# A change to a kernel

A Trainium2 kernel in raw Bass. Each change is traced through the code before it is run; then its result is given, and at the end why.

## The inputs

From the reference program:

~~~python
kernel_name = 'mk_flamingo_gated_d2_seqx_r8_eec3c5'
~~~

The reference program's inputs, by name, type and shape:

~~~text
x: float32 [64, 64, 256]
ctx_2048: float32 [64, 64, 256]
mask_BxSx4224_bf0: bool [64, 64, 528]
g_xattn: float32 [2]
g_ffn: float32 [2]
L0_xattn_wq: float32 [256, 256]
L0_xattn_wk: float32 [256, 256]
L0_xattn_wv: float32 [256, 256]
L0_xattn_wo: float32 [256, 256]
L0_ffn_w1: float32 [682, 256]
L0_ffn_w3: float32 [682, 256]
L0_ffn_w2: float32 [256, 682]
L1_xattn_w: float32 [256]
L1_xattn_u: float32 [256]
L1_ffn_router_w: float32 [256, 8]
L1_ffn_shared_gate: float32 [256, 256]
L1_ffn_shared_up: float32 [256, 256]
L1_ffn_shared_down: float32 [256, 256]
L1_ffn_w_gate: float32 [8, 256, 128]
L1_ffn_w_up: float32 [8, 256, 128]
L1_ffn_w_down: float32 [8, 128, 256]
~~~

## The kernel

This version passes the check below. Parts that the changes do not touch are left out, as marked.

~~~python
from contextlib import ExitStack
import concourse.bass as bass
from concourse import mybir
ALU = mybir.AluOpType
ACT = mybir.ActivationFunctionType
AX = mybir.AxisListType
F32 = mybir.dt.float32
F32R = mybir.dt.float32r
P = 128
EPS = 1e-5
NEG = -1e38
TRANSIT = [
# ... lines 13 to 19 stand in the diff
CHUNKS = [("M", c) for c in range(10)] + [("A", c) for c in range(6)]
SUMS = [("M", "y"), ("A", "y")]
# ... lines 22 to 25 left out
        self.on = {s: not fixed or 0 <= i - lag < blocks for s, lag in LAG.items()}
# ... lines 27 to 29 left out
        self.last = fixed and i == blocks + 1
    def count(self, stage, per, k):
        if self.fixed:
            return (self.i - LAG[stage]) * per + k
        return self.i * per + (k - LAG[stage] * per)
    def shared(self, order, name, bank=None):
# ... lines 36 to 51 left out
def build(nc, x, ctx_in, g_xattn, g_ffn, wqT, wkT, wvT, woT, w1T, w3T, w2T, decay, bonus, router,
          s_gate, s_up, s_down, e_gate, e_up, e_down, out, comb_dram):
    B, S, D = x.shape
    HID = w1T.shape[1]
    E, _, F = e_gate.shape
    NT = 4
    TOK = NT * P
    NB = B * S // TOK
    NS = TOK // S
    KH = D // P
    HC = -(-HID // P)
    HR = HID - (HC - 1) * P
    HALF = P // 2
# ... lines 65 to 74 left out
    with ExitStack() as stack:
        def sb(name, shape, dt=F32):
            return stack.enter_context(nc.sbuf_tensor(name, shape, dt))
        def sem(name):
            return stack.enter_context(nc.semaphore(name))
# ... lines 80 to 82 left out
        sums = [stack.enter_context(nc.psum_tensor(f"sums{n}", [P, TOK], F32)) for n in range(2)]
        qkv_h = sb("qkv_h", [P, 3, KH, D], F32R)
        qkv_l = sb("qkv_l", [P, 3, KH, D], F32R)
        wo = sb("wo", [P, KH, D])
        w13 = sb("w13", [P, 2, KH, HC * P], F32R)
        w2 = sb("w2", [P, HC, D], F32R)
        gate_h = sb("gate_h", [P, KH, MC, P], F32R)
        gate_l = sb("gate_l", [P, KH, MC, P], F32R)
        up_h = sb("up_h", [P, KH, MC, P], F32R)
# ... lines 92 to 99 stand in the diff
        minus_one = sb("minus_one", [P, NT])
        eps_row = sb("eps_row", [P, NT])
        before = sb("before", [P, E, E])
# ... lines 103 to 140 left out
        wk = sb("wk", [P, KH * 7 * wide])
# ... lines 142 to 149 left out
        def flat(h, c):
            return wk_parts[:, h, c, :]
        def seqs(h, c, first):
            return flat(h, c).rearrange("p (b s) -> p b s", b=NS)[:, :, first:first + S]
        OMAX, A2, E2, EV, DELTA, EA, EE = range(7)
        late = sb("late", [P, 3 * NT * D])
        x3, out_row = (late[:, n * NT * D:(n + 1) * NT * D].rearrange("p (t d) -> p t d", t=NT) for n in range(2))
        comb_sb = late[:, 2 * NT * D:].rearrange("p (a n) -> p a n", a=2)
# ... lines 158 to 173 stand in the diff
        consts_in, wo_in, route_in = sem("consts_in"), sem("wo_in"), sem("route_in")
        qkv_in = [sem(f"{name}_in") for name in ("wq", "wk", "wv")]
        tern_in, gate_in, up_in, down_in = sem("tern_in"), sem("gate_in"), sem("up_in"), sem("down_in")
        ident_zero, consts_set, gains_set, scan_zero, scan_set = (
            sem("ident_zero"), sem("consts_set"), sem("gains_set"), sem("scan_zero"), sem("scan_set"))
# ... lines 179 to 184 stand in the diff
        bn_done = {"A": sem("bn_done_a"), "W": sem("bn_done_w")}
        bn_seen = sem("bn_seen")
        mv_done = {"A": sem("mv_done_a"), "W": sem("mv_done_w")}
        var_done = {"A": sem("var_done_a"), "W": sem("var_done_w")}
        rstd_done = {"A": sem("rstd_done_a"), "W": sem("rstd_done_w")}
        shift_done = {"A": sem("shift_done_a"), "W": sem("shift_done_w")}
        z_done = {"A": sem("z_done_a"), "W": sem("z_done_w")}
        za_h_set, zm_h_set, smax_set, nsmax_set, rinv_set, rgain_set, vw_set = (
            sem("za_h_set"), sem("zm_h_set"), sem("smax_set"), sem("nsmax_set"), sem("rinv_set"), sem("rgain_set"), sem("vw_set"))
        omax_set, a2arg_set, e2arg_set, delta_set, clamp_set = (
            sem("omax_set"), sem("a2arg_set"), sem("e2arg_set"), sem("delta_set"), sem("clamp_set"))
        a2_set, e2_set, ea_set, ee_set, ev_set, scans_done, eev_set = (
            sem("a2_set"), sem("e2_set"), sem("ea_set"), sem("ee_set"), sem("ev_set"), sem("scans_done"), sem("eev_set"))
        ap_set, aq_set, num_set, den_set, dinv_set, yw_set = (
            sem("ap_set"), sem("aq_set"), sem("num_set"), sem("den_set"), sem("dinv_set"), sem("yw_set"))
        lmax_set, pexp_set, route_chain, combine_set, combT_out = (
            sem("lmax_set"), sem("pexp_set"), sem("route_chain"), sem("combine_set"), sem("combT_out"))
        rows_kept = sem("rows_kept")
        comb_in = [sem(f"comb_in{n}") for n in range(2)]
        up_full, tanh_done, gated_one, gated, weighted, hid_h_set, hid_l_set, down_done, sums_free = (
            sem("up_full"), sem("tanh_done"), sem("gated_one"), sem("gated"), sem("weighted"), sem("hid_h_set"),
            sem("hid_l_set"), sem("down_done"), sem("sums_free"))
        def bank_of(use):
            return TRANSIT.index(use) % 2
        def wait_full(eng, t, stage, name):
            n = bank_of((stage, name))
            eng.wait_ge(t_full[n], t.shared(TRANSIT, (stage, name), n))
            return transit[n]
        def wait_taken(eng, t, stage, *names, claims=None):
            last = {bank_of((stage, name)): name for name in names}
            for n, name in last.items():
                if claims is None or n != bank_of(claims):
                    eng.wait_ge(t_free[n], t.shared(TRANSIT, (stage, name), n))
        def free_of(stage, name):
            return t_free[bank_of((stage, name))]
        def is_tail(chunk):
            return chunk == ("A", HC - 1)
        def hidden_rows(chunk):
            return HALF if is_tail(chunk) else P
        def chunk_no(t, chunk):
            return t.shared(CHUNKS, chunk)
# ... lines 226 to 246 left out
        raw_qkv = wk[:, 0:n_qkv]
        raw13 = wk[:, n_qkv:n_qkv + n13].rearrange("p (w k e) -> p w k e", w=2, k=KH)
        raw2 = wk[:, n_qkv + n13:n_qkv + n13 + n2].rearrange("p (c e) -> p c e", c=HC)
        raw_gate, raw_up = (wk[:, n_qkv + n * MW:n_qkv + (n + 1) * MW] for n in range(2))
        raw_down = late[:, 0:MW]
        assert MW <= n13 and n_qkv + 2 * MW <= KH * 7 * wide
# ... lines 253 to 262 stand in the diff
        }
# ... lines 264 to 270 stand in the diff
        def _(sp):
            def attention_weights():
                for n, w in enumerate((wqT, wkT, wvT)):
                    sp.dma_start(parts[f"w{'qkv'[n]}"][0].rearrange("p (k e) -> p k e", k=KH),
                                 w.rearrange("(k p) e -> p k e", p=P)).then_inc(qkv_in[n], 16)
            def other_weights():
                sp.dma_start(raw13[:, 0], w1T.rearrange("(k p) e -> p k e", p=P)).then_inc(tern_in, 16)
                sp.dma_start(raw13[:, 1], w3T.rearrange("(k p) e -> p k e", p=P)).then_inc(tern_in, 16)
                full = (HC - 1) * P
                sp.dma_start(raw2[:, 0:HC - 1], w2T[0:full].rearrange("(c p) e -> p c e", p=P)).then_inc(tern_in, 16)
                sp.wait_ge(pads_set, 2)
                sp.dma_start(raw2[0:HR, HC - 1], w2T[full:HID]).then_inc(tern_in, 16)
                sp.dma_start(decay_sb[:], decay.rearrange("(h p) -> p h", p=P), allow_slow_non_contiguous=True).then_inc(consts_in, 16)
                sp.dma_start(bonus_sb[:], bonus.rearrange("(h p) -> p h", p=P), allow_slow_non_contiguous=True).then_inc(consts_in, 16)
# ... lines 285 to 294 stand in the diff
                    for k in range(KH):
                        sp.dma_start(four[:, k, 0:SC], shared[k * P:(k + 1) * P].rearrange("p (c f) -> p c f", f=P)).then_inc(s, 16)
                        sp.dma_start(four[:, k, SC:MC], expert[:, k * P:(k + 1) * P].rearrange("e p f -> p e f")).then_inc(s, 16)
            def turn(t):
                first = t.fixed and t.i == 0
                if first:
                    sp.dma_start(xa[:], x_rows[0]).then_inc(x_in, 16)
                    attention_weights()
                if t.second:
                    sp.wait_ge(low_set, SPLITS["down"])
                    sp.dma_start(attention_rows(t), x_rows[t.i]).then_inc(x_in, 16)
                if t.on["A"]:
                    if not first:
                        sp.wait_ge(rstd_done["A"], t.count("A", 2, 0))
                    sp.dma_start(ctx_row, ctx_rows[t.i]).then_inc(ctx_row_in, 16)
                    sp.dma_start(vals[S:P, :, 0], ctx_seqs[t.i, 0]).then_inc(ctx_val_in, 16)
                    sp.dma_start(vals[0:S, :, 1], ctx_seqs[t.i, 1]).then_inc(ctx_val_in, 16)
                    if not first and not t.second:
                        sp.wait_ge(sums_free, t.before(SUMS))
                        sp.dma_start(xa[:], x_rows[t.i]).then_inc(x_in, 16)
                if first:
                    other_weights()
                if t.on["M"]:
                    wait_taken(sp, t, "M", "combT")
# ... lines 319 to 325 stand in the diff
                        if not t.fixed or n > 2:
                            sp.wait_ge(weighted, n - 2)
                        sp.dma_start(comb_sb[:, c % 2], comb_dram[c - SC].partition_broadcast(P)).then_inc(comb_in[c % 2], 16)
                    sp.wait_ge(sums_free, t.shared(SUMS, ("M", "y")))
                    sp.dma_start(out_rows[t.i - LAG["M"]], out_row[:]).then_inc(out_done, 16)
            turns(sp, turn, turn, turn, turn)
            sp.wait_ge(out_done, 16 * NB)
            sp.wait_ge(combT_out, 16 * NB)
        @block.tensor
        def _(pe):
            pe.wait_ge(consts_set, 2)
            def keep_clock(count):
                for _ in range(count):
                    nc.tensor.matmul(up_ps[1][:, 0:P], ones[:], ones[:], start=True, stop=True)
            def weights_split(name):
                pe.wait_ge(low_set, SPLITS[name])
            def abs_sums():
                pe.wait_ge(abs_set, 4)
                pe.wait_ge(abs_w2_set, 1)
                nc.tensor.matmul(gate_ps[0][:, 0:3], ones[:], abs_sum[:], start=True, stop=True).then_inc(abs_all, 1)
            def claim(t, stage, name):
                n = bank_of((stage, name))
                before_me = t.shared(TRANSIT, (stage, name), n) - 1
                if not t.fixed or before_me > 0:
                    pe.wait_ge(t_free[n], before_me)
                return transit[n], t_full[n]
            def turn_rows(t, stage, name, source, h):
                bank, full = claim(t, stage, name)
# ... lines 354 to 356 left out
            def split_product(o, lhs, rhs, first, final, group=True):
                (lh, ll), (rh, rl) = lhs, rhs
                pairs = [(lh, rh)] + ([(lh, rl)] if rl is not None else []) + ([(ll, rh)] if ll is not None else [])
                for n, (a, b) in enumerate(pairs):
                    last = nc.tensor.matmul(o, a, b, start=first and n == 0, stop=final and n == len(pairs) - 1,
                                            skip_group_check=not group)
                return last
# ... lines 364 to 371 left out
            def q_and_k(t):
                wait_taken(pe, t, "A", "z0T0", "z0T1", claims=("A", "q0"))
                for w, name in enumerate("qk"):
                    if t.fixed and t.i == 0:
                        weights_split(f"w{name}")
                    for m in range(KH):
                        bank, full = claim(t, "A", f"{name}{m}")
# ... lines 379 to 383 left out
            def values(t):
                if t.fixed and t.i == 0:
                    weights_split("wv")
                for pair in range(2):
                    bank, full = claim(t, "A", f"v{pair}")
                    for r in range(2):
                        rows_ = slice((2 * pair + r) * P, (2 * pair + r + 1) * P)
# ... lines 391 to 394 left out
            def scores(t):
                wait_taken(pe, t, "A", "k0", "k1", claims=("A", "scores"))
                bank, full = claim(t, "A", "scores")
# ... lines 398 to 404 left out
            def probs_T(t):
                wait_taken(pe, t, "A", "scores", claims=("A", "pT"))
                bank, full = claim(t, "A", "pT")
# ... lines 408 to 410 left out
            def attend(t):
                wait_taken(pe, t, "A", "v0", "v1", "pT", claims=("A", "oT0"))
                pe.wait_ge(ctx_val_in, t.count("A", 32, 32))
                for h in range(KH):
                    bank, full = claim(t, "A", f"oT{h}")
# ... lines 416 to 420 left out
                    last.then_inc(full, 1)
            def project(t):
                wait_taken(pe, t, "A", "oT0", "oT1", claims=("A", "wo0"))
                if t.fixed and t.i == 0:
                    pe.wait_ge(wo_in, 16)
                for pair in range(2):
                    bank, full = claim(t, "A", f"wo{pair}")
# ... lines 428 to 431 left out
                    last.then_inc(full, 1)
            def y_T(t):
                pe.wait_ge(yw_set, t.count("W", KH, KH))
                for pair in range(2):
                    bank, full = claim(t, "W", f"yT{pair}")
                    for r in range(2):
                        for h in range(KH):
                            last = nc.tensor.transpose(bank[:, r * D + h * P:r * D + (h + 1) * P],
                                                       vw[:, h, (2 * pair + r) * P:(2 * pair + r + 1) * P], ident[:])
                    last.then_inc(full, 1)
# ... lines 442 to 458 stand in the diff
                wait_back(pe, gated, t, chunk, 2)
                if stage == "M":
                    _, z_h, z_l = experts_in(t)
                    for ps, wh, wl in ((gate_ps, gate_h, gate_l), (up_ps, up_h, up_l)):
                        for k in range(KH):
                            last = split_product(ps[pos][:], (wh[:, k, c], wl[:, k, c]), (z_h[:, k], z_l[:, k]),
                                                 k == 0, k == KH - 1)
                else:
# ... lines 467 to 470 left out
                    cols = slice(c * P, (c + 1) * P)
                    for w, ps in enumerate((gate_ps,) if is_tail(chunk) else (gate_ps, up_ps)):
                        for k in range(KH):
                            last = split_product(ps[pos][:], (w13[:, w, k, cols], None), (za_h[:, k], za_l[:, k]),
                                                 k == 0, k == KH - 1)
                last.then_inc(up_full, 1)
# ... lines 477 to 485 stand in the diff
                final = c == (MC if stage == "M" else HC) - 1
                pe.wait_ge(hid_h_set, chunk_no(t, chunk))
                pe.wait_ge(hid_l_set, chunk_no(t, chunk))
                if c == 0:
# ... lines 490 to 501 stand in the diff
                w, m = t.on["W"], t.on["M"]
                def m_up(*chunks):
                    for c in chunks if m else ():
                        up(t, ("M", c))
# ... lines 506 to 575 left out
                if first:
                    z_T(t1, "A", "z0T", za_row, 1)
# ... lines 578 to 584 stand in the diff
                    up(t, ("A", c))
                    if c >= 2:
                        down(t, ("A", c - 2))
# ... lines 588 to 606 left out
                for c in range(3, HC - 1):
                    f_up(c)
                z_T(t, "W", "z3T", zw_row, 2)
# ... lines 610 to 616 stand in the diff
                    for c in chunks:
                        up(t, ("M", c))
                def m_down(*chunks):
                    for c in chunks:
                        down(t, ("M", c))
# ... lines 622 to 631 left out
                m_down(MC - 3)
                z_T(t, "W", "z3T", zw_row, 2)
# ... lines 634 to 639 stand in the diff
                    if c == 1:
                        combine_T(t)
                    if c >= 3:
                        down(t, ("M", c - 3))
# ... lines 644 to 647 left out
        def _(act):
            def high(name):
                act.wait_ge(*loaded[name])
                raw, high_part, _ = parts[name]
                nc.scalar.activation(high_part, raw, ACT.Copy).then_inc(high_set, 1)
# ... lines 653 to 658 left out
            def high_parts(t, stage, which, dst, done):
                for h in range(KH):
                    bank = wait_full(act, t, stage, f"{which}{h}")
                    nc.scalar.activation(dst[:, h], bank[:], ACT.Copy).then_inc(done, 1)
# ... lines 663 to 698 left out
            def softmax(t):
# ... lines 700 to 704 left out
                last.then_inc(free_of("A", "scores"), 1)
            def probs_T(t):
                bank = wait_full(act, t, "A", "pT")
                nc.scalar.activation(probsT, bank[:], ACT.Copy).then_inc(free_of("A", "pT"), 1)
            def attend(t):
                for h in range(KH):
                    bank = wait_full(act, t, "A", f"oT{h}")
                    nc.scalar.activation(qo[:, h], bank[:], ACT.Copy).then_inc(free_of("A", f"oT{h}"), 1)
            def k_wide(t):
                for h in range(KH):
                    bank = wait_full(act, t, "W", f"z2T{h}")
                    nc.scalar.activation(kw[:, h, :, 1:S1], bank[:].rearrange("p (b s) -> p b s", b=NS), ACT.Copy).then_inc(free_of("W", f"z2T{h}"), 1)
# ... lines 717 to 720 left out
                nc.scalar.activation(seqs(h, E2, 1), seqs(h, E2, 1), ACT.Exp).then_inc(e2_set, 1)
            def readouts(t, h):
# ... lines 723 to 730 stand in the diff
                pos = CHUNKS.index(chunk) % 2
                act.wait_ge(up_full, chunk_no(t, chunk))
                wait_back(act, hid_l_set, t, chunk, 2)
                n = hidden_rows(chunk)
                nc.scalar.activation(act_sb[0:n, pos], gate_ps[pos][0:n], ACT.Tanh,
# ... lines 736 to 742 stand in the diff
                if stage == "M" and c >= SC:
                    act.wait_ge(weighted, scaled_chunk(t, c))
                else:
                    act.wait_ge(gated, chunk_no(t, chunk))
                wait_back(act, down_done, t, chunk, 2)
                n = hidden_rows(chunk)
                nc.scalar.activation(hid_h[0:n, pos], act_sb[0:n, pos], ACT.Copy).then_inc(hid_h_set, 1)
            def turn(t):
# ... lines 751 to 789 left out
                if first:
                    act.wait_ge(tern_in, 64)
                    act.wait_ge(low_set, SPLITS["wv"])
                    nc.scalar.activation(spare2, raw2, ACT.Abs, accum_out=abs_sum[:, 2:3]).then_inc(abs_w2_set, 1)
# ... lines 794 to 797 left out
                m_chunk(5, high=False)
                probs_T(t)
                if w:
# ... lines 801 to 807 stand in the diff
                normalise(t, "A", 2, xa, za_row, rstd_a, shift_a)
                m_chunk(8)
                high_parts(t, "A", "z1T", za_h, za_h_set)
                if first:
                    high("gate")
# ... lines 813 to 827 left out
                    normalise(t1, "A", 1, attention_rows(t1), za_row, rstd_a, shift_a)
                if w:
# ... lines 830 to 835 stand in the diff
                if first:
                    high_parts(t1, "A", "z0T", za_h, za_h_set)
                if w:
                    route(t)
                keep_context(t)
            def second(t):
# ... lines 842 to 858 left out
                for c in range(1, HC):
                    if c == HC - 1:
                        high_parts(t, "W", "z3T", zm_h, zm_h_set)
                    squash(t, ("A", c))
# ... lines 863 to 868 stand in the diff
                keep_context(t)
            def closing(t):
# ... lines 871 to 888 left out
                squash(t, ("M", MC - 1))
                normalise(t, "W", 2, recurrence_out(t)[0], zw_row, rstd_w, shift_w)
# ... lines 891 to 896 stand in the diff
                    squash(t, ("M", c))
                    if c == 1:
# ... lines 899 to 903 left out
        @block.gpsimd
        def _(pool):
# ... lines 906 to 911 stand in the diff
            nc.gpsimd.memset(eps_row[:], EPS)
            nc.gpsimd.memset(ident[:], 0.0).then_inc(ident_zero, 1)
            nc.gpsimd.memset(before[:], 1.0).then_inc(ident_zero, 1)
            pool.wait_ge(ident_zero, 2)
            nc.gpsimd.affine_select(out=before[:], in_=before[:], compare_op=ALU.is_gt, fill=0.0, base=0,
                                    pattern=[[1, E], [-1, E]], channel_multiplier=0).then_inc(consts_set, 1)
            nc.gpsimd.affine_select(out=ident[:], in_=ident[:], compare_op=ALU.not_equal, fill=1.0, base=0,
                                    pattern=[[-1, P]], channel_multiplier=1).then_inc(consts_set, 1)
            def row_factors(t, stage, n, stats, nmean, var, rstd, shift):
                pool.wait_ge(mv_done[stage], t.count(stage, 2, n))
                nc.gpsimd.tensor_tensor(var[:], stats[:, :, 1], eps_row[:], ALU.add).then_inc(var_done[stage], 1)
# ... lines 923 to 926 left out
                nc.gpsimd.tensor_tensor(shift[:], nmean[:], rstd[:], ALU.mult).then_inc(shift_done[stage], 1)
            def inputs(t, h):
                pool.wait_ge(omax_set, t.count("W", KH, h + 1))
                nc.gpsimd.tensor_tensor(seqs(h, E2, 1), kw[:, h, :, 1:S1], seqs(h, OMAX, 1), ALU.subtract).then_inc(e2arg_set, 1)
            def weigh_inputs(t, h):
                pool.wait_ge(e2_set, t.count("W", KH, h + 1))
                pool.wait_ge(vw_set, t.count("W", 1, 1))
                nc.gpsimd.tensor_tensor(seqs(h, EV, 1), seqs(h, E2, 1), vw[:, h].rearrange("p (b s) -> p b s", b=NS),
                                        ALU.mult).then_inc(ev_set, 1)
            def weigh_now(t, h):
                pool.wait_ge(ee_set, t.count("W", KH, h + 1))
                pool.wait_ge(scans_done, t.count("W", 2 * KH, 2 * h + 2))
                nc.gpsimd.tensor_tensor(seqs(h, A2, 1), flat(h, EE)[:, 0:TOK].rearrange("p (b s) -> p b s", b=NS),
                                        vw[:, h].rearrange("p (b s) -> p b s", b=NS), ALU.mult).then_inc(eev_set, 1)
# ... lines 941 to 948 stand in the diff
                if c >= SC:
                    pool.wait_ge(gated, chunk_no(t, chunk))
                    pool.wait_ge(comb_in[c % 2], t.count("M", 8 * E, 16 * ((c - SC) // 2 + 1)))
                    nc.gpsimd.tensor_tensor(act_sb[:, pos], act_sb[:, pos], comb_sb[:, pos], ALU.mult).then_inc(weighted, 1)
            def turn(t):
# ... lines 954 to 987 left out
                m_low(7)
                m_weigh(8)
# ... lines 990 to 996 stand in the diff
                        row_factors(Turn(1, NB, True), "A", 1, mv_a, nmean_a, var_a, rstd_a, shift_a)
                    low_hidden(t, ("A", c))
            def second(t):
                row_factors(t, "W", 1, mv_w, nmean_w, var_w, rstd_w, shift_w)
                for step in (inputs, weigh_inputs, weigh_now):
                    for h in range(KH):
                        step(t, h)
                row_factors(t, "A", 2, mv_a, nmean_a, var_a, rstd_a, shift_a)
# ... lines 1005 to 1011 stand in the diff
                    low_hidden(t, ("M", c))
                def m_weigh(c):
# ... lines 1014 to 1047 left out
        def _(dve):
            def low(name):
                raw, high_part, low_part = parts[name]
                dve.wait_ge(high_set, SPLITS[name])
                nc.vector.tensor_tensor(low_part, raw, high_part.bitcast(F32), ALU.subtract).then_inc(low_set, 1)
# ... lines 1053 to 1066 left out
            def ternary_scales():
# ... lines 1068 to 1075 left out
                nc.vector.tensor_scalar(s_prod[:, 0:1], scales[:, 0:1], scales[:, 1:2], scales[:, 2:3], ALU.mult, ALU.mult).then_inc(tern_chain, 1)
# ... lines 1077 to 1085 left out
            def absolute_sums():
                dve.wait_ge(tern_in, 64)
                for w, (_, raw, spare) in enumerate(TERNARY[:2]):
                    if w:
                        dve.wait_ge(abs_set, 2 * w)
                    nc.vector.scalar_tensor_tensor(spare, raw, -1.0, raw, ALU.mult, ALU.max).then_inc(abs_set, 1)
                    dve.wait_ge(abs_set, 2 * w + 1)
                    nc.vector.tensor_reduce(abs_sum[:, w:w + 1], spare, AX.XY, ALU.add).then_inc(abs_set, 1)
            def ternary_weights():
                dve.wait_ge(abs_set, 4)
                dve.wait_ge(abs_w2_set, 1)
# ... lines 1097 to 1102 stand in the diff
                        last = nc.vector.scalar_tensor_tensor(place, raw[:, :, part], half_s[:, w:w + 1], below[:, :, part],
                                                              ALU.is_gt, ALU.subtract)
                    last.then_inc(tern_set, 1)
            def statistics(t, stage, n, rows_in, bn, mv):
# ... lines 1107 to 1112 left out
                dve.sem_inc(bn_seen, 1)
# ... lines 1114 to 1116 left out
            def low_parts(t, stage, which, high_part, low_part, done_high, n, per):
                for h in range(KH):
                    bank = wait_full(dve, t, stage, f"{which}{h}")
                    dve.wait_ge(done_high, t.count(stage, per, n + h + 1))
                    nc.vector.tensor_tensor(low_part[:, h], bank[:], high_part[:, h].bitcast(F32),
                                            ALU.subtract).then_inc(free_of(stage, f"{which}{h}"), 1)
            def row_max(t):
                bank = wait_full(dve, t, "A", "scores")
# ... lines 1125 to 1132 left out
            def add_attention(t):
                xa = attention_rows(t)
                dve.wait_ge(rgain_set, t.count("A", 1, 1))
                for pair in range(2):
# ... lines 1137 to 1141 left out
                    last.then_inc(free_of("A", f"wo{pair}"), 1)
            def add_sums(t, stage, gain, rows_in, rows_out):
                dve.wait_ge(down_done, chunk_no(t, (stage, (MC if stage == "M" else HC) - 1)))
# ... lines 1145 to 1153 left out
            def gate(t, chunk):
                pos = CHUNKS.index(chunk) % 2
                n = chunk_no(t, chunk)
                dve.wait_ge(tanh_done, n)
                mine = act_sb[0:hidden_rows(chunk), pos]
                ups = gate_ps[pos][HALF:P] if is_tail(chunk) else up_ps[pos][:]
# ... lines 1160 to 1165 stand in the diff
                    dve.wait_ge(combT_out, t.count("M", 16, 16))
                nc.vector.tensor_tensor_scan(flat(h, OMAX), decay_row[:, h].rearrange("p b s -> p (b s)"),
                                             kw[:, h].rearrange("p b s -> p (b s)"), NEG, ALU.add, ALU.max).then_inc(omax_set, 1)
            def exponents(t, h):
                dve.wait_ge(omax_set, t.count("W", KH, h + 1))
                nc.vector.scalar_tensor_tensor(seqs(h, A2, 1), seqs(h, OMAX, 0), decay_sb[:, h:h + 1], seqs(h, OMAX, 1),
                                               ALU.add, ALU.subtract).then_inc(a2arg_set, 1)
                nc.vector.scalar_tensor_tensor(flat(h, DELTA)[:, 0:TOK].rearrange("p (b s) -> p b s", b=NS), kw[:, h, :, 1:S1],
                                               bonus_sb[:, h:h + 1], seqs(h, OMAX, 0), ALU.add, ALU.subtract).then_inc(delta_set, 1)
            def clamps(t, h):
                dve.wait_ge(delta_set, t.count("W", KH, h + 1))
                nc.vector.tensor_scalar(flat(h, EA)[:, 0:TOK], flat(h, DELTA)[:, 0:TOK], 0.0, None, ALU.max).then_inc(clamp_set, 1)
                nc.vector.tensor_scalar(flat(h, EE)[:, 0:TOK], flat(h, DELTA)[:, 0:TOK], 0.0, None, ALU.min).then_inc(clamp_set, 1)
            def scans(t, h):
                dve.wait_ge(a2_set, t.count("W", KH, h + 1))
                dve.wait_ge(ev_set, t.count("W", KH, h + 1))
                nc.vector.tensor_tensor_scan(flat(h, EV), flat(h, A2), flat(h, EV), 0.0, ALU.mult, ALU.add).then_inc(scans_done, 1)
                nc.vector.tensor_tensor_scan(flat(h, E2), flat(h, A2), flat(h, E2), 0.0, ALU.mult, ALU.add).then_inc(scans_done, 1)
            def in_seqs(part):
                return part[:, 0:TOK].rearrange("p (b s) -> p b s", b=NS)
            def read_states(t, h):
                dve.wait_ge(ea_set, t.count("W", KH, h + 1))
                dve.wait_ge(scans_done, t.count("W", 2 * KH, 2 * h + 2))
                nc.vector.tensor_tensor(in_seqs(flat(h, DELTA)), in_seqs(flat(h, EA)), seqs(h, EV, 0), ALU.mult).then_inc(ap_set, 1)
                nc.vector.tensor_tensor(in_seqs(flat(h, EA)), in_seqs(flat(h, EA)), seqs(h, E2, 0), ALU.mult).then_inc(aq_set, 1)
            def add_now(t, h):
                dve.wait_ge(eev_set, t.count("W", KH, h + 1))
                dve.wait_ge(ap_set, t.count("W", KH, h + 1))
                nc.vector.tensor_tensor(in_seqs(flat(h, DELTA)), in_seqs(flat(h, DELTA)), seqs(h, A2, 1), ALU.add).then_inc(num_set, 1)
                dve.wait_ge(aq_set, t.count("W", KH, h + 1))
                nc.vector.tensor_tensor(flat(h, EE)[:, 0:TOK], flat(h, EA)[:, 0:TOK], flat(h, EE)[:, 0:TOK], ALU.add).then_inc(den_set, 1)
# ... lines 1197 to 1200 left out
            def quotient(t, h):
                dve.wait_ge(dinv_set, t.count("W", 2 * KH, 2 * h + 2))
                dve.wait_ge(num_set, t.count("W", KH, h + 1))
                nc.vector.tensor_tensor(vw[:, h], flat(h, DELTA)[:, 0:TOK], flat(h, EE)[:, 0:TOK], ALU.mult).then_inc(yw_set, 1)
            def add_recurrence(t):
                rows_out = recurrence_out(t)[0]
                for pair in range(2):
                    bank = wait_full(dve, t, "W", f"yT{pair}")
                    two = slice(2 * pair, 2 * pair + 2)
                    last = nc.vector.scalar_tensor_tensor(rows_out[:, two].rearrange("p r d -> p (r d)"), bank[:], gains[:, 1:2],
# ... lines 1211 to 1227 stand in the diff
                nc.vector.tensor_reduce(psum_e[:], pexp[:], AX.X, ALU.add)
                nc.vector.tensor_tensor(beats[:], other, mine, ALU.is_gt)
                chained(nc.vector.tensor_tensor(ties[:], other, mine, ALU.is_equal))
                chained(nc.vector.tensor_tensor(ties[:], ties[:], before[:].unsqueeze(1).broadcast_to([P, NT, E, E]), ALU.mult))
                chained(nc.vector.tensor_tensor(beats[:], beats[:], ties[:], ALU.add))
                nc.vector.reciprocal(pinv[:], psum_e[:])
                chained(nc.vector.tensor_reduce(ranks[:], beats[:], AX.X, ALU.add))
                chained(nc.vector.tensor_scalar(ranks[:], ranks[:], 1.5, None, ALU.is_lt))
# ... lines 1236 to 1242 stand in the diff
                def m_gate(c):
                    if m:
                        gate(t, ("M", c))
# ... lines 1246 to 1286 left out
                    quotient(t, 0)
                add_attention(t)
# ... lines 1289 to 1295 stand in the diff
                    read_states(t, 1)
                    add_now(t, 1)
# ... lines 1298 to 1319 left out
                for c in range(3 if first else 2, HC - 1):
                    gate(t, ("A", c))
# ... lines 1322 to 1327 stand in the diff
                    route(t)
                add_sums(t, "A", gain_f[:, 0:1], xa, x2)
            def second(t):
# ... lines 1331 to 1362 left out
                gate(t, ("A", 2))
                add_recurrence(t)
                wait_taken(dve, t, "W", "yT0", "yT1")
                statistics(t, "W", 2, x2, bn_w, mv_w)
                for c in range(3, HC - 1):
# ... lines 1368 to 1373 stand in the diff
                def m_gate(c):
                    gate(t, ("M", c))
                rows, z_h, z_l = recurrence_out(t)
# ... lines 1377 to 1438 left out
~~~

## The check

Each version is built for the chip and then run in the instruction-level simulator with its race detector on. The run must end, and the outputs must be finite and agree with the reference within bounds. A version can fail by a data race, a semaphore race, a deadlock, NaN or inf, wrong values, a read of memory that it has not written, or a refusal by the build. The simulator fills memory that was never written with NaN and refuses most reads of bytes that still belong to an earlier tile.

## Change 1, to the kernel above

~~~diff
--- before.py
+++ after.py
@@ -13,7 +13,7 @@
     ("A", "ctxT0"), ("A", "ctxT1"), ("M", "combT"), ("W", "z2T0"), ("W", "z2T1"), ("A", "z0T0"), ("A", "z0T1"),
     ("A", "q0"), ("A", "q1"), ("A", "k0"), ("A", "k1"), ("A", "v0"), ("A", "v1"), ("A", "scores"), ("A", "pT"),
     ("A", "oT0"), ("A", "oT1"), ("A", "wo0"), ("A", "wo1"), ("A", "z1T0"), ("A", "z1T1"), ("W", "yT0"), ("W", "yT1"),
-    ("W", "z3T0"), ("W", "z3T1"), ("W", "route"),
+    ("W", "z3T0"), ("W", "z3T1"), ("W", "route"), ("W", "logits"),
 ]
 SECOND = [("A", "z0T0"), ("A", "z0T1"), ("A", "q0"), ("A", "q1"), ("A", "k0"), ("A", "k1"), ("A", "v0"), ("A", "v1"),
           ("A", "ctxT0"), ("A", "ctxT1"), ("W", "z2T0"), ("W", "z2T1")] + TRANSIT[TRANSIT.index(("A", "scores")):]
@@ -92,8 +92,8 @@
         up_l = sb("up_l", [P, KH, MC, P], F32R)
         down_h = sb("down_h", [P, MC, D], F32R)
         down_l = sb("down_l", [P, MC, D], F32R)
-        route_w = sb("route_w", [P, KH, E])
-        route_hl = sb("route_hl", [P, KH, 2, E], F32R)
+        RW = P // NT
+        route_w = sb("route_w", [P, KH, RW])
         ident = sb("ident", [P, P])
         ones = sb("ones", [P, P])
         minus_half = sb("minus_half", [P, NT])
@@ -158,16 +158,15 @@
         assert 2 * TOK == NT * D and MC * D <= 3 * NT * D
         zm_h = sb("zm_h", [P, KH, TOK], F32R)
         zm_l = sb("zm_l", [P, KH, TOK], F32R)
-        logits = sb("logits", [P, NT, E])
         lmax = sb("lmax", [P, NT])
         pexp = sb("pexp", [P, NT, E])
         psum_e = sb("psum_e", [P, NT])
         pinv = sb("pinv", [P, NT])
-        rank = sb("rank", [P, NT])
         beats, ties = (flat(1, c)[:, 0:NT * E * E].rearrange("p (r e f) -> p r e f", r=NT, e=E) for c in (DELTA, EA))
         ranks = sb("ranks", [P, NT, E])
-        combine = sb("combine", [P, NT, E])
-        combT_sb = flat(0, OMAX)[0:E, 0:TOK]
+        combine = sb("combine", [P, E, NT])
+        combT_sb = flat(0, OMAX)[0:NT * E, 0:P]
+        logitsT = flat(1, OMAX)[:, 0:P]
         act_sb = sb("act_sb", [P, 2, TOK])
         hid_h = sb("hid_h", [P, 2, TOK], F32R)
         hid_l = sb("hid_l", [P, 2, TOK], F32R)
@@ -179,6 +178,7 @@
         abs_set, abs_w2_set, abs_all, tern_chain, tern_set = (
             sem("abs_set"), sem("abs_w2_set"), sem("abs_all"), sem("tern_chain"), sem("tern_set"))
         pads_set, high_set, low_set = sem("pads_set"), sem("high_set"), sem("low_set")
+        tail_in = sem("tail_in")
         x_in, ctx_row_in, ctx_val_in, out_done = sem("x_in"), sem("ctx_row_in"), sem("ctx_val_in"), sem("out_done")
         t_full = [sem(f"t_full{n}") for n in range(2)]
         t_free = [sem(f"t_free{n}") for n in range(2)]
@@ -253,10 +253,9 @@
         spare13 = wk[:, n_qkv + n13 + n2:n_qkv + n13 + n2 + KH * HID].rearrange("p (k e) -> p k e", k=KH)
         spare2 = wk[:, 0:n2].rearrange("p (c e) -> p c e", c=HC)
         assert n_qkv + n13 + n2 + KH * HID <= KH * 7 * wide and n2 <= n_qkv
-        SPLITS = {name: n + 1 for n, name in enumerate(("wq", "wk", "wv", "route", "down", "gate", "up"))}
+        SPLITS = {name: n + 1 for n, name in enumerate(("wq", "wk", "wv", "down", "gate", "up"))}
         flat4 = "p k c f -> p (k c f)"
         parts = {
-            "route": (route_w[:], route_hl[:, :, 0], route_hl[:, :, 1]),
             "gate": (raw_gate, gate_h[:].rearrange(flat4), gate_l[:].rearrange(flat4)),
             "up": (raw_up, up_h[:].rearrange(flat4), up_l[:].rearrange(flat4)),
             "down": (raw_down, down_h[:].rearrange("p c e -> p (c e)"), down_l[:].rearrange("p c e -> p (c e)")),
@@ -264,7 +263,7 @@
         for n, name in enumerate(("wq", "wk", "wv")):
             parts[name] = (raw_qkv[:, n * KH * D:(n + 1) * KH * D], qkv_h[:, n].rearrange("p k e -> p (k e)"),
                            qkv_l[:, n].rearrange("p k e -> p (k e)"))
-        loaded = {"wq": (qkv_in[0], 16), "wk": (qkv_in[1], 16), "wv": (qkv_in[2], 16), "route": (route_in, 16),
+        loaded = {"wq": (qkv_in[0], 16), "wk": (qkv_in[1], 16), "wv": (qkv_in[2], 16),
                   "gate": (gate_in, 32 * KH), "up": (up_in, 32 * KH), "down": (down_in, 32)}
         block = stack.enter_context(nc.Block())
         @block.sync
@@ -285,10 +284,12 @@
                 sp.dma_start(gains[:, 0:2], g_xattn.partition_broadcast(P)).then_inc(consts_in, 16)
                 sp.dma_start(gains[:, 2:4], g_ffn.partition_broadcast(P)).then_inc(consts_in, 16)
                 sp.dma_start(wo[:], woT.rearrange("(k p) e -> p k e", p=P)).then_inc(wo_in, 16)
-                sp.dma_start(route_w[:], router.rearrange("(k p) e -> p k e", p=P)).then_inc(route_in, 16)
+                sp.dma_start(route_w[:, :, 0:E], router.rearrange("(k p) e -> p k e", p=P)).then_inc(route_in, 16)
                 down = raw_down.rearrange("p (c e) -> p c e", c=MC)
                 sp.dma_start(down[:, 0:SC], s_down.rearrange("(c p) e -> p c e", p=P)).then_inc(down_in, 16)
                 sp.dma_start(down[:, SC:MC], e_down.rearrange("e f d -> f e d")).then_inc(down_in, 16)
+                sp.wait_ge(abs_w2_set, 1)
+                sp.dma_start(raw2[HALF:HALF + HR, HC - 1], w2T[full:HID]).then_inc(tail_in, 16)
                 for n, (raw, shared, expert, s) in enumerate(((raw_gate, s_gate, e_gate, gate_in), (raw_up, s_up, e_up, up_in))):
                     sp.wait_ge(tern_set, n + 2)
                     four = raw.rearrange("p (k c f) -> p k c f", k=KH, c=MC)
@@ -319,7 +320,7 @@
                     if not t.fixed or t.count("M", 1, 0) > 0:
                         for half in comb_in:
                             sp.wait_ge(half, t.count("M", 8 * E, 0))
-                    sp.dma_start(comb_dram, combT_sb).then_inc(combT_out, 16)
+                    sp.dma_start(comb_dram.rearrange("e (r n) -> (e r) n", r=NT), combT_sb).then_inc(combT_out, 16)
                     sp.wait_ge(combT_out, t.count("M", 16, 16))
                     for c in range(SC, MC):
                         n = scaled_chunk(t, c)
@@ -442,17 +443,19 @@
             def route(t):
                 wait_taken(pe, t, "W", "z3T0", "z3T1", claims=("W", "route"))
                 if t.fixed and t.i == LAG["W"]:
-                    weights_split("route")
+                    pe.wait_ge(route_in, 16)
                 bank, full = claim(t, "W", "route")
                 _, z_h, z_l = recurrence_out(t)
-                for r in range(NT):
-                    rows_ = slice(r * P, (r + 1) * P)
-                    for k in range(KH):
-                        nc.tensor.matmul(bank[:, 2 * r * E:2 * (r + 1) * E], z_h[:, k, rows_], route_hl[:, k].rearrange("p a e -> p (a e)"),
-                                         start=k == 0, stop=False)
-                        last = nc.tensor.matmul(bank[:, 2 * r * E:(2 * r + 1) * E], z_l[:, k, rows_], route_hl[:, k, 0],
-                                                start=False, stop=k == KH - 1)
+                for k in range(KH):
+                    for a, z in enumerate((z_h, z_l)):
+                        for r in range(NT):
+                            last = nc.tensor.matmul(bank[r * RW:(r + 1) * RW, 0:P], route_w[:, k], z[:, k, r * P:(r + 1) * P].bitcast(F32),
+                                                    start=k == 0 and a == 0, stop=k == KH - 1 and a == 1, tile_position=(0, r * RW))
                 last.then_inc(full, 1)
+            def logits_T(t):
+                wait_taken(pe, t, "W", "route", claims=("W", "logits"))
+                bank, full = claim(t, "W", "logits")
+                nc.tensor.transpose(bank[:, 0:P], logitsT, ident[:]).then_inc(full, 1)
             def up(t, chunk):
                 stage, c = chunk
                 pos = CHUNKS.index(chunk) % 2
@@ -477,9 +480,7 @@
             def combine_T(t):
                 pe.wait_ge(combine_set, t.count("M", 1, 1))
                 bank, full = claim(t, "M", "combT")
-                for r in range(NT):
-                    last = nc.tensor.transpose(bank[0:E, r * P:(r + 1) * P], combine[:, r], ident[:])
-                last.then_inc(full, 1)
+                nc.tensor.transpose(bank[0:NT * E, 0:P], combine[:].rearrange("p e r -> p (e r)"), ident[:]).then_inc(full, 1)
             def down(t, chunk):
                 stage, c = chunk
                 pos = CHUNKS.index(chunk) % 2
@@ -490,12 +491,11 @@
                     n = t.shared(SUMS, (stage, "y")) - 1
                     if not t.fixed or n > 0:
                         pe.wait_ge(sums_free, n)
-                n = hidden_rows(chunk)
-                w = (down_h[:, c], down_l[:, c]) if stage == "M" else (w2[0:n, c], None)
+                w = (down_h[:, c], down_l[:, c]) if stage == "M" else (w2[:, c], None)
                 for r in range(NT):
                     rows_ = slice(r * P, (r + 1) * P)
-                    last = split_product(sums[r // 2][:, (r % 2) * D:(r % 2 + 1) * D],
-                                         (hid_h[0:n, pos, rows_], hid_l[0:n, pos, rows_]), w, c == 0 and r % 2 == 0, final, group=False)
+                    hid = hid_h[:, pos, rows_], None if is_tail(chunk) else hid_l[:, pos, rows_]
+                    last = split_product(sums[r // 2][:, (r % 2) * D:(r % 2 + 1) * D], hid, w, c == 0 and r % 2 == 0, final, group=False)
                 last.then_inc(down_done, 1)
             def turn(t):
                 first, t1 = t.fixed and t.i == 0, Turn(1, NB, True)
@@ -578,7 +578,10 @@
                 if w:
                     route(t)
                 down(t, ("A", HC - 2))
-                keep_clock(3)
+                if w:
+                    logits_T(t)
+                else:
+                    keep_clock(3)
                 down(t, ("A", HC - 1))
             def second(t):
                 def f_up(c):
@@ -610,7 +613,7 @@
                 f_up(HC - 1)
                 route(t)
                 down(t, ("A", HC - 2))
-                keep_clock(3)
+                logits_T(t)
                 down(t, ("A", HC - 1))
             def closing(t):
                 def m_up(*chunks):
@@ -634,6 +637,7 @@
                 m_down(MC - 2)
                 route(t)
                 m_down(MC - 1)
+                logits_T(t)
             def last(t):
                 for c in range(MC):
                     up(t, ("M", c))
@@ -723,8 +727,11 @@
                 act.wait_ge(clamp_set, t.count("W", 2 * KH, 2 * h + 2))
                 nc.scalar.activation(flat(h, EA)[:, 0:TOK], flat(h, EA)[:, 0:TOK], ACT.Exp, scale=-1.0).then_inc(ea_set, 1)
                 nc.scalar.activation(flat(h, EE)[:, 0:TOK], flat(h, EE)[:, 0:TOK], ACT.Exp).then_inc(ee_set, 1)
+            def keep_logits(t):
+                bank = wait_full(act, t, "W", "route")
+                nc.scalar.activation(logitsT, bank[:, 0:P], ACT.Copy).then_inc(free_of("W", "route"), 1)
             def route(t):
-                wait_taken(act, t, "W", "route")
+                wait_taken(act, t, "W", "logits")
                 nc.scalar.activation(pexp[:], pexp[:], ACT.Exp).then_inc(pexp_set, 1)
             def squash(t, chunk):
                 stage, c = chunk
@@ -736,7 +743,7 @@
                                      scale=0.5 if stage == "M" else half_s[0:n, 0:1]).then_inc(tanh_done, 1)
             def combine_T(t):
                 bank = wait_full(act, t, "M", "combT")
-                nc.scalar.activation(combT_sb, bank[0:E], ACT.Copy).then_inc(free_of("M", "combT"), 1)
+                nc.scalar.activation(combT_sb, bank[0:NT * E, 0:P], ACT.Copy).then_inc(free_of("M", "combT"), 1)
             def high_hidden(t, chunk):
                 stage, c = chunk
                 pos = CHUNKS.index(chunk) % 2
@@ -801,7 +808,6 @@
                     readouts(t, 1)
                 attend(t)
                 if first:
-                    high("route")
                     high("down")
                 m_chunk(6)
                 m_chunk(7)
@@ -830,6 +836,8 @@
                     high_parts(t, "W", "z3T", zm_h, zm_h_set)
                 high_hidden(t, ("A", HC - 2))
                 squash(t, ("A", HC - 1))
+                if w:
+                    keep_logits(t)
                 high_hidden(t, ("A", HC - 1))
                 if w:
                     keep_rows(t)
@@ -863,6 +871,7 @@
                     high_hidden(t, ("A", c - 1))
                     if c == 4:
                         normalise(t, "W", 2, x2, zw_row, rstd_w, shift_w)
+                keep_logits(t)
                 high_hidden(t, ("A", HC - 1))
                 keep_rows(t)
                 route(t)
@@ -891,6 +900,7 @@
                 high_hidden(t, ("M", MC - 2))
                 high_parts(t, "W", "z3T", recurrence_out(t)[1], zm_h_set)
                 high_hidden(t, ("M", MC - 1))
+                keep_logits(t)
                 route(t)
             def last(t):
                 for c in range(MC):
@@ -906,6 +916,7 @@
             nc.gpsimd.memset(raw2[:, HC - 1], 0.0).then_inc(pads_set, 1)
             tail = w13[:, 0, :, (HC - 1) * P:].rearrange("p k (a e) -> p k a e", a=2)
             nc.gpsimd.memset(tail[:, :, :, HR:].bitcast(F32), 0.0).then_inc(pads_set, 1)
+            nc.gpsimd.memset(route_w[:, :, E:], 0.0)
             nc.gpsimd.memset(ones[:], 1.0)
             nc.gpsimd.memset(minus_half[:], -0.5)
             nc.gpsimd.memset(minus_one[:], -1.0)
@@ -941,8 +952,7 @@
             def low_hidden(t, chunk):
                 pos = CHUNKS.index(chunk) % 2
                 pool.wait_ge(hid_h_set, chunk_no(t, chunk))
-                n = hidden_rows(chunk)
-                nc.gpsimd.tensor_tensor(hid_l[0:n, pos], act_sb[0:n, pos], hid_h[0:n, pos].bitcast(F32), ALU.subtract).then_inc(hid_l_set, 1)
+                nc.gpsimd.tensor_tensor(hid_l[:, pos], act_sb[:, pos], hid_h[:, pos].bitcast(F32), ALU.subtract).then_inc(hid_l_set, 1)
             def weigh_chunk(t, chunk):
                 c = chunk[1]
                 pos = CHUNKS.index(chunk) % 2
@@ -990,7 +1000,7 @@
                 m_low(8)
                 m_weigh(9)
                 m_low(9)
-                for c in range(HC):
+                for c in range(HC - 1):
                     if w and c == 2:
                         row_factors(t, "W", 2, mv_w, nmean_w, var_w, rstd_w, shift_w)
                     if t.fixed and t.i == 0 and c == 3:
@@ -1005,7 +1015,7 @@
                 for c in range(3):
                     low_hidden(t, ("A", c))
                 row_factors(t, "W", 2, mv_w, nmean_w, var_w, rstd_w, shift_w)
-                for c in range(3, HC):
+                for c in range(3, HC - 1):
                     low_hidden(t, ("A", c))
             def closing(t):
                 def m_low(c):
@@ -1097,6 +1107,8 @@
                 for w, (places, raw, below) in enumerate(TERNARY):
                     if w:
                         dve.wait_ge(tern_set, w)
+                    if raw is raw2:
+                        dve.wait_ge(tail_in, 16)
                     nc.vector.tensor_scalar(below, raw, neg_half_s[:, w:w + 1], None, ALU.is_lt).then_inc(tern_chain, 1)
                     dve.wait_ge(tern_chain, 3 + w)
                     for place, part in places:
@@ -1160,6 +1172,12 @@
                 nc.vector.scalar_tensor_tensor(mine, mine, 1.0, gate_ps[pos][0:hidden_rows(chunk)], ALU.add, ALU.mult).then_inc(gated_one, 1)
                 dve.wait_ge(gated_one, n)
                 nc.vector.tensor_tensor(mine, mine, ups, ALU.mult).then_inc(gated, 1)
+            def low_tail(t):
+                pos = CHUNKS.index(("A", HC - 1)) % 2
+                n = chunk_no(t, ("A", HC - 1))
+                dve.wait_ge(hid_h_set, n)
+                dve.wait_ge(hid_l_set, n - 1)
+                nc.vector.tensor_tensor(hid_h[HALF:P, pos], act_sb[0:HALF, pos], hid_h[0:HALF, pos].bitcast(F32), ALU.subtract).then_inc(hid_l_set, 1)
             def running_max(t, h):
                 wait_taken(dve, t, "W", f"z2T{h}")
                 if h == 0 and t.on["M"]:
@@ -1211,17 +1229,15 @@
                                                           x2[:, two].rearrange("p r d -> p (r d)"), ALU.mult, ALU.add)
                     last.then_inc(free_of("W", f"yT{pair}"), 1)
             def route(t):
-                bank = wait_full(dve, t, "W", "route")
-                both = bank[:, 0:2 * NT * E].rearrange("p (r a e) -> p r a e", r=NT, a=2)
+                bank = wait_full(dve, t, "W", "logits")
+                scores = bank[:, 0:P].rearrange("p (r a) -> p r a", r=NT)[:, :, 0:E]
                 step = [0]
                 def chained(ins):
                     step[0] += 1
                     ins.then_inc(route_chain, 1)
-                    dve.wait_ge(route_chain, t.count("W", 9, step[0]))
-                chained(nc.vector.tensor_copy(logits[:], both[:, :, 1]))
-                chained(nc.vector.tensor_tensor(logits[:], logits[:], both[:, :, 0], ALU.add))
-                chained(nc.vector.tensor_reduce(lmax[:], logits[:], AX.X, ALU.max))
-                nc.vector.tensor_tensor(pexp[:], logits[:], lmax[:].unsqueeze(2).broadcast_to([P, NT, E]), ALU.subtract).then_inc(free_of("W", "route"), 1)
+                    dve.wait_ge(route_chain, t.count("W", 7, step[0]))
+                chained(nc.vector.tensor_reduce(lmax[:], scores, AX.X, ALU.max))
+                nc.vector.tensor_tensor(pexp[:], scores, lmax[:].unsqueeze(2).broadcast_to([P, NT, E]), ALU.subtract).then_inc(free_of("W", "logits"), 1)
                 dve.wait_ge(pexp_set, t.count("W", 1, 1))
                 mine = pexp[:].unsqueeze(3).broadcast_to([P, NT, E, E])
                 other = pexp[:].unsqueeze(2).broadcast_to([P, NT, E, E])
@@ -1236,7 +1252,7 @@
                 chained(nc.vector.tensor_tensor(ranks[:], ranks[:], pexp[:], ALU.mult))
                 if t.on["M"]:
                     wait_taken(dve, t, "M", "combT")
-                nc.vector.tensor_tensor(combine[:], ranks[:], pinv[:].unsqueeze(2).broadcast_to([P, NT, E]), ALU.mult).then_inc(combine_set, 1)
+                nc.vector.tensor_tensor(combine[:].rearrange("p e r -> p r e"), ranks[:], pinv[:].unsqueeze(2).broadcast_to([P, NT, E]), ALU.mult).then_inc(combine_set, 1)
             def turn(t):
                 first, t1 = t.fixed and t.i == 0, Turn(1, NB, True)
                 w, m = t.on["W"], t.on["M"]
@@ -1289,7 +1305,6 @@
                 wait_taken(dve, t, "A", "wo0", "wo1")
                 statistics(t, "A", 2, xa, bn_a, mv_a)
                 if first:
-                    low("route")
                     low("down")
                 m_gate(7)
                 if w:
@@ -1322,6 +1337,7 @@
                 if w:
                     low_parts(t, "W", "z3T", zm_h, zm_l, zm_h_set, 0, KH)
                 gate(t, ("A", HC - 1))
+                low_tail(t)
                 if first:
                     low_parts(t1, "A", "z0T", za_h, za_l, za_h_set, 0, 2 * KH)
                 if w:
@@ -1368,6 +1384,7 @@
                     gate(t, ("A", c))
                 low_parts(t, "W", "z3T", zm_h, zm_l, zm_h_set, 0, KH)
                 gate(t, ("A", HC - 1))
+                low_tail(t)
                 route(t)
                 add_sums(t, "A", gain_f[:, 0:1], rows, x2)
             def closing(t):
~~~

### Trace

1. The diff, hunk by hunk.
 - `TRANSIT` gains `("W","logits")` at index 26. `SECOND` inherits it through its slice.
 - `route_w` becomes [P, KH, 32] F32, and `route_hl`, `logits` and `rank` go. `combine` becomes [P, E, NT], `combT_sb` [NT*E, P], and `logitsT` is new on `flat(1, OMAX)`.
 - New semaphore `tail_in`. `SPLITS`, `parts` and `loaded` lose "route".
 - SP: partial router load, second copy of the w2 tail to partitions `HALF:HALF+HR`, reshaped `comb_dram` store.
 - PE: column-tiled router, `logits_T`, single `combine_T`, `down` over all 128 rows.
 - ACT: `keep_logits`, `route` waits on logits, `combine_T` shape.
 - Pool: memset of `route_w` pads, `low_hidden` full height, tail skipped.
 - DVE: `tail_in` wait, `low_tail`, shorter `route`, strided `combine`.

2. Transit banks. By index: z3T0 23 → bank 1, z3T1 24 → bank 0, route 25 → bank 1, logits 26 → bank 0. Twenty-seven entries give 14 uses of bank 0 and 13 of bank 1. Does the odd length break alternation? After logits comes ctxT0 of the next turn, also bank 0. `claim` waits `t_free[n]` for all earlier uses of that bank, so a repeat is legal. The bodies of `shared` and `Turn` (lines 36 to 51) are left out; `bank_of` itself is by fixed index. Each full use has exactly one free: route by `keep_logits`, logits by the `pexp` subtraction.

3. Router matmul. `route_w[:, k]` is [128, 32] F32, the moving operand is `z[...].bitcast(F32)` [128, 128], and the output is `bank[r*32:(r+1)*32, 0:128]`. Row tile 0 matches the operands' start partition in SBUF and column tile 32r the output's start partition, as the Trainium skill's TensorE page requires. Both operands are F32, so dtypes match. Do four open groups in one bank clear one another? The starts are at k=0, a=0 for r=0..3; each touches its own 32-partition quadrant. The PSUM page states that groups in different quadrants of one bank are independent. Later passes (k=0, a=1; k=1) accumulate. Whether the group check is equally fine-grained is not shown by any printed line; this stays a small risk.

4. Who writes `route_w`? Columns 0:E come from DMA (`route_in`, waited by PE at 16 on the first W turn). Columns E:32 come from the Pool memset, which has no increment. Does PE read it unordered? PE begins with `pe.wait_ge(consts_set, 2)`, incremented by Pool affine_selects later in the same queue, after `pool.wait_ge(ident_zero, 2)`, whose increments are also later than this memset. Closed. The DMA and the memset cover disjoint elements.

5. Route chain: PE full on bank 1 → ACT `keep_logits` copies [128,128] to `logitsT` and frees bank 1 → PE `wait_taken(... "route", claims=("W","logits"))`; banks differ, so the wait is kept → transpose. Output partition n, column 32r+a, so `"p (r a)"` with a=32 and `0:E` yields the logits. DVE reads a single PSUM operand in each instruction.
 Is `flat(1, OMAX)` dead? Its readers (`exponents`, `inputs`) precede yT, z3T and so the route matmul. The next writer, `running_max(t,1)` on DVE, comes after DVE waited for the logits bank, hence after the transpose read it. Closed.

6. `route_chain`: chained calls are lmax, ties, ties, beats, ranks, ranks, ranks, seven, equal to the new per-turn constant 7. ACT `route` waits for the logits free before `Exp`. The count agrees.

7. Combine. `combine[:].rearrange("p e r -> p r e")` is written as [P, NT, E]. The transpose of "(e r)" gives row e*NT+r and column n; `comb_dram` viewed "(e r) n" puts it at token r*128+n of expert e. Its steps are 512 and 128 elements, so with NT=4 the grouping is contiguous. Values agree with the old layout.

8. The w2 tail. SP waits `abs_w2_set` 1, so ACT's `Abs` has read the zero padding before the duplicate lands, and the scale is unaffected. The earlier memset of `raw2[:, HC-1]` was waited by `pads_set` 2. DVE waits `tail_in` 16 under `if raw is raw2`; the `TERNARY` tuple is left out, so the identity is unseen. Could SP's wait deadlock? ACT's `Abs` needs `tern_in` 64 and `low_set` 3, whose loads are issued earlier; SP already waited `tern_set` afterwards, which itself depends on `abs_w2_set`. No new cycle. The up load, which may overlie `raw2`, waits `tern_set` 3.

9. Tail product. `hid_h[0:64]` holds high parts and `hid_h[64:128]` low parts; `w2` rows 64 onward repeat the tail weights, and pad rows are zero. `hid = hid_h[...], None if is_tail(chunk) else hid_l[...]` parses as a two-element tuple, so one matmul gives high plus low. Both `low_tail` inputs start at partition 0, so no quadrant mismatch between inputs.

10. Ordering around `low_tail`, with n the tail's count and pos 1 (index 15). It waits `hid_h_set` n; ACT's copy before that waited `down_done` n-2, so the old `hid_h[64:128, 1]` reader is finished. `act_sb` pos 1 is rewritten by the `squash` of n+2, which waits `hid_l_set` n. PE `down` waits `hid_l_set` n before reading the upper half.

11. Is `hid_l_set` now raced by two engines? Pool gives n-1; `dve.wait_ge(hid_l_set, n - 1)` puts DVE's increment after it. Could Pool's n+1 arrive before DVE's n? Pool n+1 waits `hid_h_set` n+1, which ACT issues after `gated` n+1. That `gate` follows `low_tail` in the DVE queue. The Trainium skill calls VectorE's queue strict FIFO and has the next op wait for the pipe to empty unless it is not held. Here `gate` n+1 also reads PSUM and has its own `gated_one` wait, so `gated` comes from a later instruction. The existing `beats` write in `route` also relies on a later DVE completion. Closed.

12. Deadlock around the tail, `turn`/`second`. DVE: low_parts z3T, gate tail, low_tail, route. ACT: squash tail, `keep_logits`, high_hidden tail, route. PE: route, down(HC-2), logits_T, down(HC-1). PE route needs only z3T frees, which precede `low_tail` on DVE. `keep_logits` then runs, high_hidden sets n, and low_tail proceeds. down(HC-2) needs Pool's n-1, set already possible. logits_T needs `keep_logits`; DVE route follows. In `closing`, high_hidden(MC-1) precedes `keep_logits`, so m_down(MC-1) is not starved before logits_T. No cycle.

13. "route" leaving `SPLITS` renumbers down 4, gate 5, up 6; `high("route")` and `low("route")` go together, so counts stay consistent. SP's `SPLITS["down"]` wait follows. Pool stops at `range(HC - 1)` in both A loops, and `low_tail` follows both DVE tail gates. SBUF need shrinks in net, since three buffers go.

14. No fault is found. The riskiest new access is the DVE increment of `hid_l_set` and its write to `hid_h[64:128]`; `dve.wait_ge(hid_h_set, n)` with `dve.wait_ge(hid_l_set, n - 1)` closes it. The residue is the group check's view of four open column-tile groups and the unseen `TERNARY` identity. The forecast is a pass.

Verdict before the run: it passes the check (chance of passing: 79 in 100).

### Result

The version passed the check. It also gave the right result on a Trainium2 chip.

## Why change 1 passed

A near version failed with a semaphore race:

~~~text
SemaphoreRace: Pool (I-3778) increments semaphore 185:hid_l_set from 5 to 6 and is not ordered after PE (I-584)'s wait for it >= 5, which can be met by Pool (I-3776) (incremented it to 5) and also by this update: on hardware the wait may pass after either.
~~~

From that version to this one (the hunks that bear on the fault; 2 others are left out):

~~~diff
--- before.py
+++ after.py
@@ -955,8 +952,4 @@
             def low_hidden(t, chunk):
                 pos = CHUNKS.index(chunk) % 2
-                if is_tail(chunk):
-                    pool.wait_ge(tail_l_set, t.count("A", 1, 1))
-                    pool.sem_inc(hid_l_set, 1)
-                    return
                 pool.wait_ge(hid_h_set, chunk_no(t, chunk))
                 nc.gpsimd.tensor_tensor(hid_l[:, pos], act_sb[:, pos], hid_h[:, pos].bitcast(F32), ALU.subtract).then_inc(hid_l_set, 1)
@@ -1008,5 +1001,5 @@
                 m_weigh(9)
                 m_low(9)
-                for c in range(HC):
+                for c in range(HC - 1):
                     if w and c == 2:
                         row_factors(t, "W", 2, mv_w, nmean_w, var_w, rstd_w, shift_w)
@@ -1023,5 +1016,5 @@
                     low_hidden(t, ("A", c))
                 row_factors(t, "W", 2, mv_w, nmean_w, var_w, rstd_w, shift_w)
-                for c in range(3, HC):
+                for c in range(3, HC - 1):
                     low_hidden(t, ("A", c))
             def closing(t):
@@ -1182,6 +1175,8 @@
             def low_tail(t):
                 pos = CHUNKS.index(("A", HC - 1)) % 2
-                dve.wait_ge(hid_h_set, chunk_no(t, ("A", HC - 1)))
-                nc.vector.tensor_tensor(hid_h[HALF:P, pos], act_sb[0:HALF, pos], hid_h[0:HALF, pos].bitcast(F32), ALU.subtract).then_inc(tail_l_set, 1)
+                n = chunk_no(t, ("A", HC - 1))
+                dve.wait_ge(hid_h_set, n)
+                dve.wait_ge(hid_l_set, n - 1)
+                nc.vector.tensor_tensor(hid_h[HALF:P, pos], act_sb[0:HALF, pos], hid_h[0:HALF, pos].bitcast(F32), ALU.subtract).then_inc(hid_l_set, 1)
             def running_max(t, h):
                 wait_taken(dve, t, "W", f"z2T{h}")
~~~

The tightest place is `hid_l_set`, now raised by two engines. In the near version Pool handled the tail with `pool.wait_ge(tail_l_set, ...)` then `pool.sem_inc(hid_l_set, 1)`. The message says Pool I-3778 takes it from 5 to 6, unordered after PE I-584's wait for >= 5, which Pool I-3776 should meet. Likely I-3776 is the `tensor_tensor` of chunk ("A", 4), I-3778 that `sem_inc`, and I-584 the wait of `down(t, ("A", HC - 2))`.

The deciding rule is in the Trainium skill's PSUM page: a sequencer-only instruction waits for earlier ones to be dispatched, not completed. So the tail's increment could be the fifth to land, and PE would read `hid_l` of chunk 4 before it is written. Waiting on `tail_l_set` says nothing about I-3776.

Here the tail's increment rides on the DVE subtraction itself, behind `dve.wait_ge(hid_l_set, n - 1)`. With n = 6 it starts only once the value is 5, so a wait for >= 5 is already met and 6 can only mean the tail. Pool's n + 1 is held through `hid_h_set`, `gated` and the DVE queue, where the next `gate` follows `low_tail`. Both Pool loops now leave out the tail (`range(HC - 1)` and `range(3, HC - 1)`), so the tail is counted once.

The trace in hindsight. The forecast was right. Step 11 decided it: it asked whether two engines race on `hid_l_set` and closed it with `dve.wait_ge(hid_l_set, n - 1)`, the line the near version lacked. Step 12 has a false statement, harmless: "PE route needs only z3T frees"; on the first W turn it also has `pe.wait_ge(route_in, 16)`, and `claim` waits for earlier uses of the bank. Step 13's "shrinks in net" rests on E; the build took it. The run settles step 3's doubt about four open groups in one bank's quadrants, and step 8's doubt about `raw is raw2` for this run, whose values came out right. Steps 2 and 10 rest on left-out bodies of `shared` and `wait_back`.

To carry over. When a second engine takes over one increment of a counted semaphore, check that its increment is ordered after the increments that each earlier wait counts, or after that wait, since a bare `sem_inc` with no such wait before it can land before an earlier compute instruction of its own engine completes.
